# A change to a kernel

A Trainium2 kernel in raw Bass. Each change is traced through the code before it is run; then its result is given, and at the end why.

## The inputs

From the reference program:

~~~python
kernel_name = 'mk_adaln_attn_ffn_d1_seqx_r8_682e4a'
~~~

The reference program's inputs, by name, type and shape:

~~~text
x: float32 [4, 256, 256]
fside_BxSxS_0: float32 [4, 256, 256]
cond_512: float32 [4, 64]
L0_cond_w: float32 [256]
L0_cond_u: float32 [256]
L0_attn_w_qkv: float32 [768, 256]
L0_attn_b_qkv: float32 [768]
L0_attn_w_out: float32 [256, 256]
L0_attn_b_out: float32 [256]
L0_cond2_w: float32 [256]
L0_cond2_u: float32 [256]
L0_ffn_W_up: float32 [1024, 256]
L0_ffn_W_gate: float32 [1024, 256]
L0_ffn_W_down: float32 [256, 1024]
~~~

## The kernel

This version passes the check below. Parts that the changes do not touch are left out, as marked.

~~~python
import math
from contextlib import ExitStack
import concourse.bass as bass
from concourse import mybir
from concourse.alu_op_type import AluOpType as ALU
ACT = mybir.ActivationFunctionType
AX = mybir.AxisListType
F32 = mybir.dt.float32
F16 = mybir.dt.float16
BF16 = mybir.dt.bfloat16
P = 128
B, T, C = 4, 256, 256
TD = 64
H, HD = 16, 16
E = 1024
CT = C // P
QT = T // P
ET = E // P
EG = 2
NG = ET // EG
CW = CT * T
HP = H // 2
NJ = HP // CT
NT = 6
PAIR = 2 * HD
SOFTMAX_SCALE = HD ** -0.5
CLAMP = 30.0
EXP_CLAMP = math.exp(CLAMP)
DEN_MIN = 1e-8
QUANT_EPS = 1e-8
X_SCALE = 16.0
ROUND = 1.5 * 2 ** 23
MASKED = -1e30
STACK = 64
ROW_MAX = STACK - 1
HALF_ONES = 0x3C003C00
V_W, V_U, V_BQ, V_BK, V_BO, V_BV, V_COLS = 0, 4, 8, 10, 12, 14, 16
def build(nc, x_d, k_d, cond_d, vec_d, wqkv_d, wo_d, wup_d, wgate_d, wdown_d, out_d):
    with ExitStack() as ctx:
        def sb(name, shape, dt=F32):
            return ctx.enter_context(nc.sbuf_tensor(name, shape, dt))
        def sem(name):
            return ctx.enter_context(nc.semaphore(name))
# ... lines 44 to 67 left out
        extra = [sb(f"extra{c}", [P, 2, CW]) for c in range(2)]
        fwd = [sb(f"fwd{c}", [P, 2, CW]) for c in range(2)]
        bwd = [sb(f"bwd{c}", [P, 2, CW]) for c in range(2)]
# ... lines 71 to 96 left out
        wide = [ctx.enter_context(nc.psum_tensor(f"wide{i}", [P, 2, 512], F32)) for i in range(2)]
        attn_ps = ctx.enter_context(nc.psum_tensor("attn_ps", [P, QT, 512], F32))
        acc_ps = ctx.enter_context(nc.psum_tensor("acc_ps", [P, CT, T], F32))
        turn_ps = ctx.enter_context(nc.psum_tensor("turn_ps", [P, CT, T], F32))
# ... lines 101 to 113 left out
        prod_done = [sem(f"prod_done{c}") for c in range(2)]
        fwd_done = [sem(f"fwd_done{c}") for c in range(2)]
        bwd_done = [sem(f"bwd_done{c}") for c in range(2)]
        fwd_extra = [sem(f"fwd_extra{c}") for c in range(2)]
        sum_done = [sem(f"sum_done{c}") for c in range(2)]
# ... lines 119 to 123 left out
        numsig_done, wkv1_done, wkv2_done = (sem(n) for n in ("numsig_done", "wkv1_done", "wkv2_done"))
        qk_done, hi_done, lo_done = ([sem(f"{n}_{side}") for side in "qk"] for n in ("proj_done", "hi_done", "lo_done"))
        v_proj_done, v_copied, stack_ones, stack_in, max_row_in = (
            sem(n) for n in ("v_proj_done", "v_copied", "stack_ones", "stack_in", "max_row_in"))
        score_done, max_done, max_turned, neg_done, score_t_done, prob_done, av_done = (
            sem(n) for n in ("score_done", "max_done", "max_turned", "neg_done", "score_t_done",
                             "prob_done", "av_done"))
        rowlog_done, rowrec_done, heads_t_done, proj_done, x1_done = (
            sem(n) for n in ("rowlog_done", "rowrec_done", "heads_t_done", "proj_done", "x1_done"))
# ... lines 133 to 142 left out
        SPREAD = ((0, 0), (1, 0), (0, 1))
        def flat(ap):
            return ap.rearrange("p a b -> p (a b)")
        block = ctx.enter_context(nc.Block())
        @block.sync
        def _(sp):
            sp.dma_start(k_t[:, 0], k_d[:, 0]).then_inc(k_in0, 16)
            sp.dma_start(x_t[:, 0], x_d[:, 0]).then_inc(x_in0, 16)
            sp.dma_start(wqkv[:, :, :], wqkv_d).then_inc(wqkv_in, 16)
            sp.dma_start(k_t[:, 1:B], k_d[:, 1:B]).then_inc(k_in, 16)
            sp.dma_start(x_t[:, 1:B], x_d[:, 1:B]).then_inc(x_in, 16)
            for i, w_d in enumerate((wup_d, wgate_d, wdown_d)):
                sp.dma_start(w_raw[i][:, :], w_d).then_inc(w_in[i], 16)
            sp.dma_start(wo[:, :, :], wo_d).then_inc(wo_in, 16)
            sp.wait_ge(zeros_q, 2)
            for b in range(B):
                stack = stacks[b % 2]
                sp.wait_ge(stack_ones, b % 2 + 1)
                if b >= 2:
                    sp.wait_ge(score_t_done, NT * (b - 1))
                for side in (1, 0):
                    sp.wait_ge(hi_done[side], b + 1)
                    for r, parts in enumerate(SPREAD):
                        if parts[side] == 0:
                            sp.dma_start(stack[r::4, side, :, :], halves[:, side, 0, :, :]).then_inc(stack_in, 16)
                    sp.wait_ge(lo_done[side], b + 1)
                    for r, parts in enumerate(SPREAD):
                        if parts[side] == 1:
                            sp.dma_start(stack[r::4, side, :, :], halves[:, side, 1, :, :]).then_inc(stack_in, 16)
                sp.wait_ge(neg_done, b + 1)
                sp.dma_start(stack[ROW_MAX::STACK, 0, :, :], neg_max[:, :]).then_inc(max_row_in, 16)
                if b:
                    sp.wait_ge(y_done, b)
                    sp.dma_start(out_d[:, b - 1], x_t[:, b - 1]).then_inc(y_out_in, 16)
            sp.wait_ge(y_done, B)
            sp.dma_start(out_d[:, B - 1], x_t[:, B - 1]).then_inc(y_out_in, 16)
            sp.wait_ge(y_out_in, 16 * B)
        @block.gpsimd
        def _(pool):
            def values_of_keys(b):
                pool.wait_ge(ek_done, b + 1)
                nc.gpsimd.tensor_tensor(ek[b % 2][:, 0, :], ek[b % 2][:, 1, :], flat(k_t[:, b]),
                                        ALU.mult).then_inc(ekv_done, 1)
            def extra_products(c, b):
                pool.wait_ge(ex_done[c], b + 1)
                nc.gpsimd.tensor_tensor(extra[c][:, 0, :], extra[c][:, 1, :], flat(k_t[:, b]),
                                        ALU.mult).then_inc(prod_done[c], 1)
            def add_extra(c, b):
                pool.wait_ge(prod_done[c], b + 1)
                pool.wait_ge(fwd_done[c], 4 * b + 4)
                nc.gpsimd.tensor_tensor(fwd[c][:, :, :], fwd[c][:, :, :], extra[c][:, :, :],
                                        ALU.add).then_inc(fwd_extra[c], 1)
            def sums(c, b):
                pool.wait_ge(fwd_extra[c], b + 1)
                pool.wait_ge(bwd_done[c], 4 * b + 4)
                nc.gpsimd.tensor_tensor(fwd[c][:, :, :], fwd[c][:, :, :], bwd[c][:, :, :],
                                        ALU.add).then_inc(sum_done[c], 1)
            def gate_first(b):
                pool.wait_ge(sigx_done, b + 1)
                pool.wait_ge(sum_done[0], b + 1)
                nc.gpsimd.tensor_tensor(fwd[0][:, 0, :], fwd[0][:, 0, :], sig_x[:, b],
                                        ALU.mult).then_inc(numsig_done, 1)
            def bound_weights(i):
                pool.wait_ge(scaled_done, i + 1)
                nc.gpsimd.tensor_scalar(w_raw[i][:, :], w_raw[i][:, :], ROUND + 1.0, ROUND - 1.0,
                                        ALU.min, ALU.max).then_inc(round_done, 1)
            def low_hidden(b, g):
                pool.wait_ge(hidhi_done, NG * b + g + 1)
                if g >= 2:
                    pool.wait_ge(down_done, NG * b + g - 1)
                nc.gpsimd.tensor_tensor(hid_lo[:, g % 2], hid[:, g % 2], hid_hi[:, g % 2],
                                        ALU.subtract).then_inc(hidlo_done, 1)
            nc.gpsimd.memset(identity[:, :], 0.0).then_inc(blank, 1)
            nc.gpsimd.memset(mask_qk[:, :], 0.0).then_inc(blank, 1)
            nc.gpsimd.memset(mask_kq[:, :], 0.0).then_inc(blank, 1)
            nc.gpsimd.memset(ones[:, :], 1.0).then_inc(ident_made, 1)
            for i in range(2):
                nc.gpsimd.memset(stacks[i][:, 0].bitcast(mybir.dt.uint32), 0).then_inc(zeros_q, 1)
                nc.gpsimd.memset(stacks[i][:, 1].bitcast(mybir.dt.uint32), HALF_ONES).then_inc(stack_ones, 1)
            for c in range(2):
                nc.gpsimd.memset(bwd[c][:, :, T - 1::T], 0.0).then_inc(tails_zero, 1)
            nc.gpsimd.memset(v_pad[:, :, :], 0.0).then_inc(v_zeros, 1)
            nc.gpsimd.memset(ones_pad[:, 0:HD], 0.0).then_inc(v_ones, 1)
            nc.gpsimd.memset(ones_pad[:, HD:PAIR], 1.0).then_inc(v_ones, 1)
            nc.gpsimd.memset(ones_pad[:, PAIR:PAIR + HD], 0.0).then_inc(v_ones, 1)
            pool.wait_ge(blank, 3)
            nc.gpsimd.affine_select(out=identity[:, :], in_=identity[:, :], compare_op=ALU.not_equal, fill=1.0,
                                    base=0, pattern=[[-1, P]], channel_multiplier=1).then_inc(ident_made, 1)
            nc.gpsimd.affine_select(out=mask_qk[:, :], in_=mask_qk[:, :], compare_op=ALU.is_ge, fill=MASKED,
                                    base=0, pattern=[[-1, P]], channel_multiplier=1).then_inc(masks_made, 1)
            nc.gpsimd.affine_select(out=mask_kq[:, :], in_=mask_kq[:, :], compare_op=ALU.is_ge, fill=MASKED,
                                    base=0, pattern=[[1, P]], channel_multiplier=-1).then_inc(masks_made, 1)
            pool.wait_ge(ident_made, 2)
            nc.gpsimd.tensor_copy(identity_b[:, :], identity[:, :]).then_inc(ident_made, 1)
            pool.wait_ge(wkv1_done, 1)
            extra_products(1, 0)
            values_of_keys(1)
            extra_products(0, 1)
            add_extra(1, 0)
            sums(1, 0)
            for i in range(3):
                bound_weights(i)
            values_of_keys(2)
            for b in range(1, B):
                more = b + 1 < B
                if more:
                    extra_products(0, b + 1)
                extra_products(1, b)
                pool.wait_ge(x2lo_done, b)
                add_extra(1, b)
                if more:
                    add_extra(0, b + 1)
                low_hidden(b - 1, 0)
                if b + 2 < B:
                    values_of_keys(b + 2)
                low_hidden(b - 1, 1)
                if more:
                    gate_first(b + 1)
                low_hidden(b - 1, 2)
                low_hidden(b - 1, 3)
        @block.scalar
        def _(act):
            def log_and_exp():
                nc.scalar.preload_act_table_set("natural_log_exp_and_others")
            def key_exp(b):
                if b >= 2:
                    act.wait_ge(fwd_done[1], 4 * (b - 1))
                    act.wait_ge(bwd_done[1], 4 * (b - 1))
                nc.scalar.activation(ek[b % 2][:, 1, :], flat(k_t[:, b]), ACT.Exp).then_inc(ek_exp, 1)
            def extra_exp(c, b):
                if b:
                    act.wait_ge(fwd_extra[c], b)
                for ct in range(CT):
                    u = V_U + 2 * c + ct
                    ex = nc.scalar.activation(extra[c][:, 1, ct * T:(ct + 1) * T], k_t[:, b, ct, :], ACT.Exp,
                                              bias=vec[:, u:u + 1])
                ex.then_inc(ex_exp[c], 1)
            def first_reciprocal(c, b):
                act.wait_ge(den_done[c], b + 1)
                nc.scalar.activation(rec[c][:, :], fwd[c][:, 1, :], ACT.Ln).then_inc(log_done[c], 1)
                act.wait_ge(log_done[c], b + 1)
                nc.scalar.activation(rec[c][:, :], rec[c][:, :], ACT.Exp, scale=-1.0).then_inc(rec_done[c], 1)
            def sigmoid_x(b):
                nc.scalar.activation(sig_x[:, b, :], flat(x_t[:, b]), ACT.Exp, scale=-1.0).then_inc(negx_exp, 1)
                act.wait_ge(negx_exp, b + 1)
                nc.scalar.activation(sig_x[:, b, :], sig_x[:, b, :], ACT.Ln, bias=1.0).then_inc(x_log, 1)
                act.wait_ge(x_log, b + 1)
                nc.scalar.activation(sig_x[:, b, :], sig_x[:, b, :], ACT.Exp, scale=-1.0).then_inc(sigx_done, 1)
            def sigmoid_x_by_tanh(b):
                nc.scalar.activation(sig_x[:, b, :], flat(x_t[:, b]), ACT.Tanh, scale=0.5).then_inc(tanhx_done, 1)
                act.wait_ge(tanhx_done, b - 1)
                nc.scalar.activation(sig_x[:, b, :], sig_x[:, b, :], ACT.Copy, scale=0.5,
                                     bias=0.5).then_inc(sigx_done, 1)
            def high_halves(b, side):
                bias, bank = ((V_BQ, acc_ps), (V_BK, turn_ps))[side]
                act.wait_ge(qk_done[side], b + 1)
                if b:
                    act.wait_ge(stack_in, 32 * len(SPREAD) * b)
                for ct in range(CT):
                    hi = nc.scalar.activation(halves[:, side, 0, ct, :], bank[:, ct, :], ACT.Identity,
                                              bias=vec[:, bias + ct:bias + ct + 1])
                hi.then_inc(hi_done[side], 1)
            def copy_values(b):
                act.wait_ge(v_proj_done, b + 1)
                if not b:
                    act.wait_ge(v_zeros, 1)
                for kt in range(QT):
                    src = wide[1][:, 0, kt * C:(kt + 1) * C].rearrange("p (h d) -> p h d", h=H)
                    out = v_pad[:, kt, HD:].rearrange("p (h d) -> p h d", h=H)[:, :, 0:HD]
                    copied = nc.scalar.activation(out, src, ACT.Copy)
                copied.then_inc(v_copied, 1)
            def minus_maxima(b):
                act.wait_ge(max_turned, b + 1)
                nc.scalar.activation(neg_max[:, :], turn_ps[0:H, 0, :], ACT.Copy, scale=-1.0).then_inc(neg_done, 1)
            def exp_probs(b, j):
                act.wait_ge(score_t_done, NT * b + j + 1)
                nc.scalar.activation(probs[:, j, :], flat(wide[j % 2][:, :, :]), ACT.Exp,
                                     scale=SOFTMAX_SCALE).then_inc(prob_done, 1)
            def row_reciprocals(b):
                act.wait_ge(av_done, b + 1)
                nc.scalar.activation(row_rec[:, :], attn_ps[:, 1, :], ACT.Ln).then_inc(rowlog_done, 1)
                act.wait_ge(rowlog_done, b + 1)
                nc.scalar.activation(row_rec[:, :], row_rec[:, :], ACT.Exp, scale=-1.0).then_inc(rowrec_done, 1)
            def tanh_x1(b):
                act.wait_ge(x1_done, 2 * b + 2)
                nc.scalar.activation(x2[:, :], flat(x_t[:, b]), ACT.Tanh, scale=0.5).then_inc(tanh1_done, 1)
            def silu_up(b, e):
                act.wait_ge(ug_done, ET * b + e + 1)
                if e >= 2:
                    act.wait_ge(hid_done, ET * b + e - 1)
                nc.scalar.activation(silu[:, e % 2], attn_ps[:, e % 2, 0:T], ACT.Silu,
                                     scale=up_scale[:, 0:1]).then_inc(silu_done, 1)
            def high_hidden(b, g):
                act.wait_ge(hid_done, ET * b + EG * (g + 1))
                if g >= 2:
                    act.wait_ge(down_done, NG * b + g - 1)
                nc.scalar.activation(hid_hi[:, g % 2], hid[:, g % 2], ACT.Copy).then_inc(hidhi_done, 1)
# ... lines 340 to 368 left out
                    high_halves(0, 0)
            copy_values(0)
            def scale_weights(i):
                act.wait_ge(inv_done, 1)
                nc.scalar.activation(w_raw[i][:, :], w_raw[i][:, :], ACT.Copy,
                                     scale=w_inv[:, i:i + 1], bias=ROUND).then_inc(scaled_done, 1)
            def ternary_weights(i):
                act.wait_ge(round_done, i + 1)
                nc.scalar.activation(w_tern[i][:, :], w_raw[i][:, :], ACT.Copy, bias=-ROUND).then_inc(tern_done, 1)
            for b in range(B):
                more, f = b + 1 < B, b - 1
                if b:
                    row_reciprocals(f)
                    if b + 2 < B:
                        key_exp(b + 2)
                    copy_values(b)
                    nc.scalar.preload_act_table(ACT.Silu)
                    if more and b + 1 >= 2:
                        sigmoid_x_by_tanh(b + 1)
                    tanh_x1(f)
                    for e in range(ET):
                        silu_up(f, e)
                        if e % EG == 0 and e:
                            high_hidden(f, e // EG - 1)
                        if e == 5:
                            minus_maxima(b)
                    log_and_exp()
                    high_hidden(f, NG - 1)
                else:
                    for i in range(3):
                        scale_weights(i)
                    key_exp(2)
                    ternary_weights(0)
                    minus_maxima(0)
                    ternary_weights(1)
                    exp_probs(0, 0)
                    exp_probs(0, 1)
                    first_reciprocal(0, 1)
                    exp_probs(0, 2)
                    ternary_weights(2)
                    first_reciprocal(1, 0)
                    for j in range(3, NT):
                        exp_probs(0, j)
                    high_halves(1, 1)
                    high_halves(1, 0)
                if more and b:
                    first_reciprocal(0, b + 1)
                if b:
                    exp_probs(b, 0)
                    first_reciprocal(1, b)
                    for j in range(1, NT):
                        exp_probs(b, j)
                        if more and j in (2, 4):
                            high_halves(b + 1, 1 if j == 2 else 0)
                if b + 2 < B:
                    extra_exp(0, b + 2)
                if more:
                    extra_exp(1, b + 1)
            f = B - 1
            row_reciprocals(f)
            nc.scalar.preload_act_table(ACT.Silu)
            tanh_x1(f)
            for e in range(ET):
                silu_up(f, e)
                if e % EG == 0 and e:
                    high_hidden(f, e // EG - 1)
            high_hidden(f, NG - 1)
        @block.vector
        def _(dve):
            def clamp_keys(b):
                dve.wait_ge(ek_exp, b + 1)
                nc.vector.tensor_scalar(ek[b % 2][:, 1, :], ek[b % 2][:, 1, :], EXP_CLAMP, None,
                                        ALU.min).then_inc(ek_done, 1)
            def clamp_extra(c, b):
                dve.wait_ge(ex_exp[c], b + 1)
                nc.vector.tensor_scalar(extra[c][:, 1, :], extra[c][:, 1, :], EXP_CLAMP, None,
                                        ALU.min).then_inc(ex_done[c], 1)
            def scan_ready(b, half):
                if half:
                    dve.wait_ge(ek_done, b + 1)
                else:
                    dve.wait_ge(ekv_done, b + 1)
            def forward(c, b, half):
                if b:
                    dve.wait_ge((wkv1_done, wkv2_done)[c], b)
                scan_ready(b, half)
                for ct in range(CT):
                    d = decay[:, 2 * c + ct, b, :].broadcast_to([P, T])
                    nc.vector.tensor_tensor_scan(fwd[c][:, half, ct * T:(ct + 1) * T], d,
                                                 ek[b % 2][:, half, ct * T:(ct + 1) * T], 0.0,
                                                 ALU.mult, ALU.add).then_inc(fwd_done[c], 1)
            def backward(c, b, half):
                scan_ready(b, half)
                for ct in range(CT):
                    d = decay[:, 2 * c + ct, b, :].broadcast_to([P, T - 1])
                    lo, hi = ct * T, (ct + 1) * T
                    after, at = slice(hi - 1, lo, -1), slice(hi - 2, lo - 1 if lo else None, -1)
                    nc.vector.tensor_tensor_scan(bwd[c][:, half, at], ek[b % 2][:, half, after], d, 0.0,
                                                 ALU.add, ALU.mult).then_inc(bwd_done[c], 1)
            def sums(c, b):
                dve.wait_ge(fwd_extra[c], b + 1)
                dve.wait_ge(bwd_done[c], 4 * b + 4)
                nc.vector.tensor_tensor(fwd[c][:, :, :], fwd[c][:, :, :], bwd[c][:, :, :],
                                        ALU.add).then_inc(sum_done[c], 1)
            def bound_denominator(c, b):
                dve.wait_ge(sum_done[c], b + 1)
                nc.vector.tensor_scalar(fwd[c][:, 1, :], fwd[c][:, 1, :], DEN_MIN, None,
                                        ALU.max).then_inc(den_done[c], 1)
            def refine(c, b):
                dve.wait_ge(rec_done[c], b + 1)
                nc.vector.tensor_tensor(err[c][:, :], fwd[c][:, 1, :], rec[c][:, :],
                                        ALU.mult).then_inc(err_done[c], 1)
                dve.wait_ge(err_done[c], b + 1)
                nc.vector.scalar_tensor_tensor(err[c][:, :], err[c][:, :], 2.0, rec[c][:, :],
                                               ALU.subtract, ALU.mult).then_inc(recn_done[c], 1)
            def first_wkv(b):
                dve.wait_ge(recn_done[0], b + 1)
                dve.wait_ge(numsig_done, b + 1)
                if b:
                    dve.wait_ge(v_proj_done, b)
                nc.vector.scalar_tensor_tensor(flat(wkv1[:, :, :]), fwd[0][:, 0, :], gain[:, 0, b, :], err[0][:, :],
                                               ALU.mult, ALU.mult).then_inc(wkv1_done, 1)
            def second_wkv(b):
                dve.wait_ge(recn_done[1], b + 1)
                nc.vector.scalar_tensor_tensor(wkv2[:, b, :], fwd[1][:, 0, :], gain[:, 1, b, :], err[1][:, :],
                                               ALU.mult, ALU.mult).then_inc(wkv2_done, 1)
            def low_halves(b, side):
                bias, bank = ((V_BQ, acc_ps), (V_BK, turn_ps))[side]
                dve.wait_ge(hi_done[side], b + 1)
                if b:
                    dve.wait_ge(stack_in, 32 * len(SPREAD) * b)
                for ct in range(CT):
                    lo = nc.vector.scalar_tensor_tensor(
                        halves[:, side, 1, ct, :], bank[:, ct, :], vec[:, bias + ct:bias + ct + 1],
                        halves[:, side, 0, ct, :], ALU.add, ALU.subtract)
                lo.then_inc(lo_done[side], 1)
            def maxima(b, j):
                if j == 0 and b:
                    dve.wait_ge(max_turned, b)
                dve.wait_ge(score_done, NT * b + j + 1)
                if j < 2:
                    qt, pair0, per = 0, 4 * j, 4
                else:
                    qt, pair0, per = 1, 2 * (j - 2), 2
                out = row_max[:, qt, :].rearrange("p (a q) -> p a q", a=2)[:, :, pair0:pair0 + per]
                src = wide[j % 2][:, :, :].rearrange("p a (q k) -> p a q k", q=per)
                nc.vector.tensor_reduce(out, src, AX.X, ALU.max).then_inc(max_done, 1)
            def normalize(b):
                dve.wait_ge(rowrec_done, b + 1)
                nc.vector.tensor_tensor(flat(heads_t[:, :, :]), attn_ps[:, 0, :], row_rec[:, :],
                                        ALU.mult).then_inc(heads_t_done, 1)
            def residual(b):
                dve.wait_ge(proj_done, b + 1)
                for ct in range(CT):
                    nc.vector.scalar_tensor_tensor(x_t[:, b, ct, :], acc_ps[:, ct, :],
                                                   bo_v[:, ct:ct + 1], x_t[:, b, ct, :],
                                                   ALU.add, ALU.add).then_inc(x1_done, 1)
            def ffn_input(b):
                dve.wait_ge(tanh1_done, b + 1)
                dve.wait_ge(wkv2_done, b + 1)
                nc.vector.scalar_tensor_tensor(flat(x2_hi[:, :, :]), x2[:, :], 1.0, wkv2[:, b, :],
                                               ALU.add, ALU.mult).then_inc(x2hi_done, 1)
                dve.wait_ge(x2hi_done, b + 1)
                nc.vector.scalar_tensor_tensor(x2[:, :], x2[:, :], 1.0, wkv2[:, b, :],
                                               ALU.add, ALU.mult).then_inc(x2_done, 1)
                dve.wait_ge(x2_done, b + 1)
                nc.vector.tensor_tensor(flat(x2_lo[:, :, :]), x2[:, :], flat(x2_hi[:, :, :]),
                                        ALU.subtract).then_inc(x2lo_done, 1)
            def gate(b, e):
                dve.wait_ge(silu_done, ET * b + e + 1)
                g = e // EG
                if g >= 2 and e % EG == 0:
                    dve.wait_ge(hidlo_done, NG * b + g - 1)
                nc.vector.tensor_tensor(hid[:, g % 2, e % EG], silu[:, e % 2], attn_ps[:, e % 2, T:2 * T],
                                        ALU.mult).then_inc(hid_done, 1)
            def finish(b):
                dve.wait_ge(down_done, NG * (b + 1))
                nc.vector.scalar_tensor_tensor(flat(x_t[:, b]), flat(acc_ps[:, :, :]), out_scale[:, 0:1],
                                               flat(x_t[:, b]), ALU.mult, ALU.add).then_inc(y_done, 1)
            def first_gate(b):
                for half in (1, 0):
                    if half == 0 or b == 0:
                        forward(0, b, half)
                    backward(0, b, half)
                    dve.wait_ge(fwd_done[0], 4 * b + (2 if half else 4))
                    dve.wait_ge(prod_done[0], b + 1)
                    with_extra, summed = (den_extra, den_sum) if half else (fwd_extra[0], sum_done[0])
                    nc.vector.tensor_tensor(fwd[0][:, half, :], fwd[0][:, half, :], extra[0][:, half, :],
                                            ALU.add).then_inc(with_extra, 1)
                    dve.wait_ge(with_extra, b + 1)
                    dve.wait_ge(bwd_done[0], 4 * b + (2 if half else 4))
                    nc.vector.tensor_tensor(fwd[0][:, half, :], fwd[0][:, half, :], bwd[0][:, half, :],
                                            ALU.add).then_inc(summed, 1)
                    dve.wait_ge(summed, b + 1)
                    if half:
                        nc.vector.tensor_scalar(fwd[0][:, 1, :], fwd[0][:, 1, :], DEN_MIN, None,
                                                ALU.max).then_inc(den_done[0], 1)
                refine(0, b)
                dve.wait_ge(sigx_done, b + 1)
                nc.vector.tensor_tensor(fwd[0][:, 0, :], fwd[0][:, 0, :], sig_x[:, b],
                                        ALU.mult).then_inc(numsig_done, 1)
                first_wkv(b)
            clamp_keys(0)
            dve.wait_ge(ek_done, 1)
            nc.vector.tensor_tensor(ek[0][:, 0, :], ek[0][:, 1, :], flat(k_t[:, 0]), ALU.mult).then_inc(ekv_done, 1)
            clamp_extra(0, 0)
            dve.wait_ge(cond_in, 16)
            nc.vector.tensor_reduce(tsum[:, :], cond_b[:, :, :], AX.X, ALU.add).then_inc(tsum_done, 1)
            dve.wait_ge(ex_done[0], 1)
            nc.vector.tensor_tensor(extra[0][:, 0, :], extra[0][:, 1, :], flat(k_t[:, 0]),
                                    ALU.mult).then_inc(prod_done[0], 1)
            dve.wait_ge(expt_done, 1)
            nc.vector.tensor_scalar(exp_t[:, :], exp_t[:, :], 1.0, None, ALU.add).then_inc(tfsum_done, 1)
            dve.wait_ge(tfsum_done, 1)
            nc.vector.reciprocal(tf[:, :], exp_t[:, :]).then_inc(tf_done, 1)
            dve.wait_ge(tf_done, 1)
            nc.vector.tensor_scalar(half_tf[:, :], tf[:, :], 0.5, 0.5, ALU.mult, ALU.add).then_inc(half_done, 1)
            nc.vector.tensor_scalar(gain[:, 0, :, 0], tf[:, :], -0.2, -0.8, ALU.mult, ALU.add).then_inc(gain_done, 1)
            nc.vector.tensor_scalar(gain[:, 1, :, 0], tf[:, :], -0.1 * X_SCALE, -0.4 * X_SCALE,
                                    ALU.mult, ALU.add).then_inc(gain_done, 1)
            dve.wait_ge(half_done, 1)
            dve.wait_ge(decayw_done, 1)
            for i in range(4):
                nc.vector.tensor_scalar(decay[:, i, :, 0], half_tf[:, :], decay_w[:, i:i + 1], None,
                                        ALU.mult).then_inc(decay_done, 1)
            dve.wait_ge(decay_done, 4)
            dve.wait_ge(gain_done, 2)
            dve.wait_ge(tails_zero, 2)
            first_gate(0)
            for half in (1, 0):
                if half:
                    clamp_extra(1, 0)
                    clamp_keys(1)
                backward(1, 0, half)
                low_halves(0, half)
                forward(1, 0, half)
            clamp_extra(0, 1)
            for b in range(B):
                more, f = b + 1 < B, b - 1
                if b:
                    normalize(f)
                    if more:
                        forward(0, b + 1, 0)
                        backward(0, b + 1, 0)
                    residual(f)
                    if b + 2 < B:
                        clamp_keys(b + 2)
                    ffn_input(f)
                    maxima(b, 0)
                    maxima(b, 1)
                    gate(f, 0)
                    gate(f, 1)
                    maxima(b, 2)
                    gate(f, 2)
                    maxima(b, 3)
                    gate(f, 3)
                    maxima(b, 4)
                    gate(f, 4)
                    maxima(b, 5)
                    sums(1, b)
                    gate(f, 5)
                    bound_denominator(1, b)
                    if more:
                        sums(0, b + 1)
                    gate(f, 6)
                    if more:
                        bound_denominator(0, b + 1)
                    gate(f, 7)
                else:
                    dve.wait_ge(abs_total, 1)
                    nc.vector.tensor_scalar(w_scale[:, :], acc_ps[:, 0, 0:3], 1.0 / (C * E), QUANT_EPS,
                                            ALU.mult, ALU.add).then_inc(scale_done, 1)
                    dve.wait_ge(scale_done, 1)
                    nc.vector.reciprocal(w_inv[:, :], w_scale[:, :]).then_inc(inv_done, 1)
                    nc.vector.tensor_scalar(up_scale[:, :], w_scale[:, 0:1], 1.0 / X_SCALE, None,
                                            ALU.mult).then_inc(scale_done, 1)
                    nc.vector.tensor_tensor(gd_scale[:, :], w_scale[:, 1:2], w_scale[:, 2:3],
                                            ALU.mult).then_inc(scale_done, 1)
                    dve.wait_ge(scale_done, 3)
                    nc.vector.tensor_scalar(out_scale[:, :], gd_scale[:, :], 1.0 / X_SCALE, None,
                                            ALU.mult).then_inc(scale_done, 1)
                    for j in range(NT):
                        maxima(0, j)
                        if j == 0:
                            forward(0, 1, 1)
                    dve.wait_ge(bo_total, 1)
                    nc.vector.tensor_tensor(bo_v[:, :], acc_ps[:, 1, 0:2], vec[:, V_BO:V_BO + 2],
                                            ALU.add).then_inc(bo_done, 1)
                    bound_denominator(1, 0)
                    first_gate(1)
                    clamp_keys(2)
                    dve.wait_ge(scale_done, 4)
                    dve.wait_ge(bo_done, 1)
                if more:
                    for half in (1, 0):
                        backward(1, b + 1, half)
                    if b:
                        refine(0, b + 1)
                        first_wkv(b + 1)
                if b:
                    finish(f)
                refine(1, b)
                second_wkv(b)
                if more:
                    forward(1, b + 1, 1)
                    low_halves(b + 1, 1)
                    forward(1, b + 1, 0)
                    if not b:
                        low_halves(b + 1, 0)
                if b + 2 < B:
                    forward(0, b + 2, 1)
                    backward(0, b + 2, 1)
                if more:
                    if b:
                        low_halves(b + 1, 0)
                    if b + 2 < B:
                        clamp_extra(0, b + 2)
                    clamp_extra(1, b + 1)
            f = B - 1
            normalize(f)
            residual(f)
            ffn_input(f)
            for g in range(NG):
                for e in range(EG):
                    gate(f, EG * g + e)
                    if e == 0 and g:
                        dve.wait_ge(hidhi_done, NG * f + g)
# ... lines 696 to 704 left out
        def _(pe):
            def queries_or_keys(b, side):
                bank = (acc_ps, turn_ps)[side]
                if side == 1:
                    pe.wait_ge(wkv1_done, b + 1)
                if side == 0 and b > 1:
                    pe.wait_ge(y_done, b - 1)
                if side == 0 and b == 1:
                    pe.wait_ge(bo_done, 1)
                if side == 1 and b:
                    pe.wait_ge(neg_done, b)
                for et in range(CT):
                    for dt in range(CT):
                        at = side * C + et * P
                        mm = nc.tensor.matmul(bank[:, et, :], wqkv[:, dt, at:at + P],
                                              wkv1[:, dt, :], start=(et == 0 and dt == 0),
                                              stop=(dt == CT - 1), skip_group_check=True)
                mm.then_inc(qk_done[side], 1)
            def values(b):
                if b:
                    pe.wait_ge(prob_done, NT * b)
                for kt in range(QT):
                    for dt in range(CT):
                        mm = nc.tensor.matmul(wide[1][:, 0, kt * C:(kt + 1) * C], wkv1[:, dt, kt * P:(kt + 1) * P],
                                              wqkv[:, dt, 2 * C:3 * C], start=(kt == 0 and dt == 0),
                                              stop=(dt == CT - 1), skip_group_check=True)
                mm.then_inc(v_proj_done, 1)
            def keep_busy(n, bank):
                for _ in range(n):
                    nc.tensor.matmul(bank, identity_b[:, :],
                                     mask_kq[:, :].unsqueeze(1).broadcast_to([P, 4, P]), start=True, stop=True)
# ... lines 736 to 763 left out
            def rows(b, side, a, pair, n, lo, hi):
                return stacks[b % 2][STACK * a:STACK * a + n, side, pair, lo:hi]
            def scores(b, j):
                if j == 0:
                    pe.wait_ge(stack_in, 32 * len(SPREAD) * (b + 1))
                if j == 1:
                    pe.wait_ge(v_copied, b + 1)
                if j >= 2:
                    pe.wait_ge(max_done, NT * b + j - 1)
                pair0, per, width = (4 * j, 4, P) if j < 2 else (2 * (j - 2), 2, T)
                q0 = 0 if j < 2 else P
                tile = wide[j % 2][:, :, :].rearrange("p a (q k) -> p a q k", q=per)
                for a in range(2):
                    nc.tensor.matmul(tile[:, a, :, width - P:width], identity_b[:, :],
                                     mask_qk[:, :].unsqueeze(1).broadcast_to([P, per, P]),
                                     start=True, stop=False, skip_group_check=True)
                for i in range(per):
                    for a in range(2):
                        mm = nc.tensor.matmul(tile[:, a, i, :], rows(b, 0, a, pair0 + i, ROW_MAX, q0, q0 + P),
                                              rows(b, 1, a, pair0 + i, ROW_MAX, 0, width),
                                              start=False, stop=True, skip_group_check=True)
                mm.then_inc(score_done, 1)
            def turn_maxima(b):
                pe.wait_ge(max_done, NT * b + NT)
                for qt in range(QT):
                    mm = nc.tensor.transpose(turn_ps[0:H, 0, qt * P:(qt + 1) * P], row_max[:, qt, :],
                                             identity[:, :])
                mm.then_inc(max_turned, 1)
            def score_t(b, j):
                pair0, per, k0, width = (2 * j, 2, 0, T) if j < 4 else (4 * (j - 4), 4, P, P)
                if j == 0:
                    pe.wait_ge(max_row_in, 16 * (b + 1))
                if j >= 2:
                    pe.wait_ge(prob_done, NT * b + j - 1)
                tile = wide[j % 2][:, :, :].rearrange("p a (s q) -> p a s q", s=per)
                for a in range(2):
                    nc.tensor.matmul(tile[:, a, :, 0:P], identity_b[:, :],
                                     mask_kq[:, :].unsqueeze(1).broadcast_to([P, per, P]),
                                     start=True, stop=False, skip_group_check=True)
                for i in range(per):
                    for a in range(2):
                        mm = nc.tensor.matmul(tile[:, a, i, :],
                                              rows(b, 1, a, pair0 + i, STACK, k0, k0 + P),
                                              rows(b, 0, a, pair0 + i, STACK, T - width, T),
                                              start=False, stop=True, skip_group_check=True)
                mm.then_inc(score_t_done, 1)
            def weigh(b, j):
                if j == 0:
                    pe.wait_ge(v_copied, b + 1)
                    if b:
                        pe.wait_ge(hid_done, ET * b)
                pe.wait_ge(prob_done, NT * b + j + 1)
                per, kt, q0 = (2, 0, 0) if j < 4 else (4, 1, P)
                prob = probs[:, j, :].rearrange("p (a s q) -> p a s q", a=2, s=per)
                for first in range(0, 2 * per, 4):
                    for what in range(2):
                        for i in range(first, first + 4):
                            h = (4 * j if j < 4 else 8 * (j - 4)) + i
                            lo, ct, second = 32 * (i % 4), h // 8, h // 4 % 2
                            at = PAIR * h + HD * (1 - second)
                            left = (v_pad[:, kt, at:at + PAIR] if what == 0
                                    else ones_pad[:, HD * (1 - second):HD * (1 - second) + PAIR])
                            mm = nc.tensor.matmul(attn_ps[lo:lo + 32, what, ct * T + q0:(ct + 1) * T], left,
                                                  prob[:, i % 2, i // 2, :], start=(j == 0),
                                                  stop=(second == 1 and (j >= 4 or q0 == 0)),
                                                  skip_group_check=True)
                if j == NT - 1:
                    mm.then_inc(av_done, 1)
            def project(b):
                pe.wait_ge(heads_t_done, b + 1)
                for et in range(CT):
                    for dt in range(CT):
                        mm = nc.tensor.matmul(acc_ps[:, et, :], wo[:, dt, et * P:(et + 1) * P], heads_t[:, dt, :],
                                              start=(et == 0 and dt == 0), stop=(dt == CT - 1),
                                              skip_group_check=True)
                mm.then_inc(proj_done, 1)
            pe.wait_ge(ident_made, 1)
            pe.wait_ge(den_done[0], 1)
            for _ in range(12):
                nc.tensor.matmul(wide[0][:, 0, 0:P], ones[:, :], ones[:, :], start=True, stop=True)
            pe.wait_ge(wqkv_in, 16)
            queries_or_keys(0, 1)
            queries_or_keys(0, 0)
# ... lines 847 to 850 left out
            for b in range(B):
                more, f = b + 1 < B, b - 1
                if b:
                    values(b)
# ... lines 855 to 858 left out
                    up_gate(f, 1)
                    scores(b, 2)
                    up_gate(f, 2)
                    scores(b, 3)
                    up_gate(f, 3)
                    scores(b, 4)
                    up_gate(f, 4)
                    scores(b, 5)
                    down(f, 0)
                    up_gate(f, 5)
                    turn_maxima(b)
                    up_gate(f, 6)
                    down(f, 1)
                    up_gate(f, 7)
                    down(f, 2)
                else:
                    pe.wait_ge(abs_done, 3)
                    pe.wait_ge(lo_done[0], 1)
                    nc.tensor.matmul(acc_ps[:, 0, 0:3], ones[:, :], abs_sum[:, :], start=True,
                                     stop=True).then_inc(abs_total, 1)
                    pe.wait_ge(wo_in, 16)
                    pe.wait_ge(inv_done, 1)
                    for et in range(CT):
                        for dt in range(CT):
                            mm = nc.tensor.matmul(acc_ps[:, 1, et:et + 1], wo[:, dt, et * P:(et + 1) * P],
                                                  vec[:, V_BV + dt:V_BV + dt + 1], start=(dt == 0),
                                                  stop=(dt == CT - 1), skip_group_check=True)
                    mm.then_inc(bo_total, 1)
                    for j in range(NT):
                        scores(0, j)
                    turn_maxima(0)
                    for j in range(NT):
                        score_t(0, j)
                        if j >= 1:
                            weigh(0, j - 1)
                    queries_or_keys(1, 1)
                    weigh(0, NT - 1)
                    queries_or_keys(1, 0)
                    pe.wait_ge(tern_done, 3)
                    continue
                score_t(b, 0)
                score_t(b, 1)
                down(f, 3)
                score_t(b, 2)
                weigh(b, 0)
                score_t(b, 3)
                if more:
                    queries_or_keys(b + 1, 1)
                weigh(b, 1)
                score_t(b, 4)
                weigh(b, 2)
                if more:
                    queries_or_keys(b + 1, 0)
                score_t(b, 5)
                weigh(b, 3)
                weigh(b, 4)
                weigh(b, 5)
            f = B - 1
            keep_busy(9, wide[1][:, 1, :])
# ... lines 918 to 925 left out
def kernel(x, fside_BxSxS_0, cond_512, L0_cond_w, L0_cond_u, L0_attn_w_qkv, L0_attn_b_qkv, L0_attn_w_out,
# ... lines 927 to 930 left out
    def tiles_first(a):
        a = np.asarray(a)
        return np.ascontiguousarray(a.reshape(a.shape[0] // P, P, -1).transpose(1, 0, 2))
    def tokens(a):
        return np.ascontiguousarray(np.asarray(a).reshape(B, T, CT, P).transpose(3, 0, 2, 1))
# ... lines 936 to 954 left out
    aps = [nc.dram_tensor(n, a.shape, mybir.dt.from_np(a.dtype), kind="ExternalInput").ap()
           for n, a in arrays.items()]
    out = nc.dram_tensor("out_d", (P, B, CT, T), F32, kind="ExternalOutput").ap()
# ... lines 958 to 962 left out
~~~

## The check

Each version is built for the chip and then run in the instruction-level simulator with its race detector on. The run must end, and the outputs must be finite and agree with the reference within bounds. A version can fail by a data race, a semaphore race, a deadlock, NaN or inf, wrong values, a read of memory that it has not written, or a refusal by the build. The simulator fills memory that was never written with NaN and refuses most reads of bytes that still belong to an earlier tile.

## Change 1, to the kernel above

~~~diff
--- before.py
+++ after.py
@@ -192,11 +192,6 @@
                 pool.wait_ge(fwd_done[c], 4 * b + 4)
                 nc.gpsimd.tensor_tensor(fwd[c][:, :, :], fwd[c][:, :, :], extra[c][:, :, :],
                                         ALU.add).then_inc(fwd_extra[c], 1)
-            def sums(c, b):
-                pool.wait_ge(fwd_extra[c], b + 1)
-                pool.wait_ge(bwd_done[c], 4 * b + 4)
-                nc.gpsimd.tensor_tensor(fwd[c][:, :, :], fwd[c][:, :, :], bwd[c][:, :, :],
-                                        ALU.add).then_inc(sum_done[c], 1)
             def gate_first(b):
                 pool.wait_ge(sigx_done, b + 1)
                 pool.wait_ge(sum_done[0], b + 1)
@@ -234,12 +229,12 @@
                                     base=0, pattern=[[1, P]], channel_multiplier=-1).then_inc(masks_made, 1)
             pool.wait_ge(ident_made, 2)
             nc.gpsimd.tensor_copy(identity_b[:, :], identity[:, :]).then_inc(ident_made, 1)
-            pool.wait_ge(wkv1_done, 1)
+            pool.wait_ge(hi_done[1], 1)
             extra_products(1, 0)
+            pool.wait_ge(hi_done[0], 1)
             values_of_keys(1)
+            pool.wait_ge(score_done, 1)
             extra_products(0, 1)
-            add_extra(1, 0)
-            sums(1, 0)
             for i in range(3):
                 bound_weights(i)
             values_of_keys(2)
@@ -249,16 +244,16 @@
                     extra_products(0, b + 1)
                 extra_products(1, b)
                 pool.wait_ge(x2lo_done, b)
-                add_extra(1, b)
                 if more:
                     add_extra(0, b + 1)
+                add_extra(1, b)
                 low_hidden(b - 1, 0)
                 if b + 2 < B:
                     values_of_keys(b + 2)
                 low_hidden(b - 1, 1)
+                low_hidden(b - 1, 2)
                 if more:
                     gate_first(b + 1)
-                low_hidden(b - 1, 2)
                 low_hidden(b - 1, 3)
         @block.scalar
         def _(act):
@@ -378,7 +373,8 @@
             for b in range(B):
                 more, f = b + 1 < B, b - 1
                 if b:
-                    row_reciprocals(f)
+                    if b > 1:
+                        row_reciprocals(f)
                     if b + 2 < B:
                         key_exp(b + 2)
                     copy_values(b)
@@ -395,9 +391,10 @@
                     log_and_exp()
                     high_hidden(f, NG - 1)
                 else:
-                    for i in range(3):
-                        scale_weights(i)
+                    scale_weights(0)
                     key_exp(2)
+                    scale_weights(1)
+                    scale_weights(2)
                     ternary_weights(0)
                     minus_maxima(0)
                     ternary_weights(1)
@@ -409,12 +406,13 @@
                     first_reciprocal(1, 0)
                     for j in range(3, NT):
                         exp_probs(0, j)
+                    row_reciprocals(0)
                     high_halves(1, 1)
                     high_halves(1, 0)
-                if more and b:
-                    first_reciprocal(0, b + 1)
                 if b:
                     exp_probs(b, 0)
+                    if more:
+                        first_reciprocal(0, b + 1)
                     first_reciprocal(1, b)
                     for j in range(1, NT):
                         exp_probs(b, j)
@@ -547,8 +545,7 @@
                                                flat(x_t[:, b]), ALU.mult, ALU.add).then_inc(y_done, 1)
             def first_gate(b):
                 for half in (1, 0):
-                    if half == 0 or b == 0:
-                        forward(0, b, half)
+                    forward(0, b, half)
                     backward(0, b, half)
                     dve.wait_ge(fwd_done[0], 4 * b + (2 if half else 4))
                     dve.wait_ge(prod_done[0], b + 1)
@@ -595,18 +592,20 @@
             dve.wait_ge(gain_done, 2)
             dve.wait_ge(tails_zero, 2)
             first_gate(0)
+            clamp_extra(1, 0)
+            clamp_keys(1)
             for half in (1, 0):
-                if half:
-                    clamp_extra(1, 0)
-                    clamp_keys(1)
                 backward(1, 0, half)
-                low_halves(0, half)
+            low_halves(0, 1)
+            clamp_extra(0, 1)
+            low_halves(0, 0)
+            for half in (1, 0):
                 forward(1, 0, half)
-            clamp_extra(0, 1)
             for b in range(B):
                 more, f = b + 1 < B, b - 1
                 if b:
-                    normalize(f)
+                    if b > 1:
+                        normalize(f)
                     if more:
                         forward(0, b + 1, 0)
                         backward(0, b + 1, 0)
@@ -615,8 +614,8 @@
                         clamp_keys(b + 2)
                     ffn_input(f)
                     maxima(b, 0)
+                    gate(f, 0)
                     maxima(b, 1)
-                    gate(f, 0)
                     gate(f, 1)
                     maxima(b, 2)
                     gate(f, 2)
@@ -625,15 +624,15 @@
                     maxima(b, 4)
                     gate(f, 4)
                     maxima(b, 5)
-                    sums(1, b)
-                    gate(f, 5)
-                    bound_denominator(1, b)
                     if more:
                         sums(0, b + 1)
-                    gate(f, 6)
+                    gate(f, 5)
                     if more:
                         bound_denominator(0, b + 1)
+                    gate(f, 6)
+                    sums(1, b)
                     gate(f, 7)
+                    bound_denominator(1, b)
                 else:
                     dve.wait_ge(abs_total, 1)
                     nc.vector.tensor_scalar(w_scale[:, :], acc_ps[:, 0, 0:3], 1.0 / (C * E), QUANT_EPS,
@@ -649,14 +648,18 @@
                                             ALU.mult).then_inc(scale_done, 1)
                     for j in range(NT):
                         maxima(0, j)
-                        if j == 0:
-                            forward(0, 1, 1)
+                        if j == 2:
+                            clamp_keys(2)
                     dve.wait_ge(bo_total, 1)
                     nc.vector.tensor_tensor(bo_v[:, :], acc_ps[:, 1, 0:2], vec[:, V_BO:V_BO + 2],
                                             ALU.add).then_inc(bo_done, 1)
+                    first_gate(1)
+                    dve.wait_ge(prod_done[1], 1)
+                    dve.wait_ge(fwd_done[1], 4)
+                    nc.vector.tensor_tensor(fwd[1][:, :, :], fwd[1][:, :, :], extra[1][:, :, :],
+                                            ALU.add).then_inc(fwd_extra[1], 1)
+                    sums(1, 0)
                     bound_denominator(1, 0)
-                    first_gate(1)
-                    clamp_keys(2)
                     dve.wait_ge(scale_done, 4)
                     dve.wait_ge(bo_done, 1)
                 if more:
@@ -669,6 +672,8 @@
                     finish(f)
                 refine(1, b)
                 second_wkv(b)
+                if not b:
+                    normalize(0)
                 if more:
                     forward(1, b + 1, 1)
                     low_halves(b + 1, 1)
@@ -831,6 +836,8 @@
                     mm.then_inc(av_done, 1)
             def project(b):
                 pe.wait_ge(heads_t_done, b + 1)
+                if b + 1 < B:
+                    pe.wait_ge(lo_done[0], b + 2)
                 for et in range(CT):
                     for dt in range(CT):
                         mm = nc.tensor.matmul(acc_ps[:, et, :], wo[:, dt, et * P:(et + 1) * P], heads_t[:, dt, :],
@@ -876,6 +883,11 @@
                     pe.wait_ge(lo_done[0], 1)
                     nc.tensor.matmul(acc_ps[:, 0, 0:3], ones[:, :], abs_sum[:, :], start=True,
                                      stop=True).then_inc(abs_total, 1)
+                    keep_busy(3, attn_ps[:, 1, :])
+                    for j in range(NT):
+                        scores(0, j)
+                        keep_busy(1, attn_ps[:, 1, :])
+                    turn_maxima(0)
                     pe.wait_ge(wo_in, 16)
                     pe.wait_ge(inv_done, 1)
                     for et in range(CT):
@@ -884,15 +896,13 @@
                                                   vec[:, V_BV + dt:V_BV + dt + 1], start=(dt == 0),
                                                   stop=(dt == CT - 1), skip_group_check=True)
                     mm.then_inc(bo_total, 1)
-                    for j in range(NT):
-                        scores(0, j)
-                    turn_maxima(0)
+                    keep_busy(5, attn_ps[:, 1, :])
                     for j in range(NT):
                         score_t(0, j)
                         if j >= 1:
                             weigh(0, j - 1)
+                    weigh(0, NT - 1)
                     queries_or_keys(1, 1)
-                    weigh(0, NT - 1)
                     queries_or_keys(1, 0)
                     pe.wait_ge(tern_done, 3)
                     continue
~~~

### Trace

1. The hunks in order.
- Pool: `sums` removed. `wait_ge(wkv1_done, 1)` becomes `hi_done[1]`, `hi_done[0]` and `score_done` waits. `add_extra(1, 0)` and `sums(1, 0)` are removed.
- Pool loop: `add_extra(0, b + 1)` goes first, and `low_hidden(b - 1, 2)` goes before `gate_first(b + 1)`.
- ACT: `row_reciprocals(0)` moves to trip 0, `key_exp(2)` goes between the scalings, and `first_reciprocal(0, b + 1)` goes after `exp_probs(b, 0)`.
- DVE: `first_gate` always runs `forward`. The prologue is reordered and `normalize(0)` moves to trip 0. Gates and sums are reordered, `clamp_keys(2)` moves to j == 2, and there is a new `fwd[1] + extra[1]` add followed by `sums(1, 0)`.
- PE: `project` gains a `lo_done[0]` wait. `keep_busy` writes `attn_ps[:, 1, :]`, the bo matmuls follow `turn_maxima(0)`, and `weigh(0, 5)` precedes `queries_or_keys(1, 1)`.

2. Pool prologue: can the new waits close a cycle? `hi_done[1]` and `hi_done[0]` come from ACT after PE's `queries_or_keys(0, ...)`, which need `wkv1_done` 1. That comes from `first_gate(0)`, whose products DVE makes itself. `score_done` 1 needs `stack_in` 96 (six DMAs of 16), hence both `low_halves(0, ...)`. Before those, DVE needs `ex_exp[1]` 1, `ek_exp` 2, `ekv_done` 1 and `ex_exp[0]` 2. The first three increments of `ekv_done`'s chain for batch 0 are DVE's own. `extra_exp(0, 1)` waits for `fwd_extra[0]` 1, also DVE's. Its call stands in left-out ACT lines, which cannot be checked. No printed link returns to a Pool instruction behind these waits.

3. Removed `wkv1_done` wait: what did it protect? `extra_products(0, 1)` overwrites `extra[0][:, 0]`, read by `first_gate(0)`. `pool.wait_ge(ex_done[c], b + 1)` with value 2 is met by `clamp_extra(0, 1)`, which DVE issues after `first_gate(0)` finished its adds. `ek[1][:, 0]` has no earlier reader.

4. `clamp_keys(2)` at j == 2. ACT reaches `key_exp(2)` after `scale_weights(0)`, which needs `inv_done` 1, already produced before `maxima`. `key_exp(2)` overwrites `ek[0][:, 1]` after `fwd_done[1]` 4 and `bwd_done[1]` 4, the last scans of batch 0. Batch 1 lives in `ek[1]`, so `first_gate(1)` is not disturbed. `values_of_keys(2)` waits for `ek_done` 3, later on DVE than every batch-0 read of `ek[0][:, 0]`.

5. `first_gate(1)` counts. `fwd_done[0]` is 4 after batch 0. `forward(0, 1, 1)` makes it 6, matching `4 * b + 2`; half 0 makes it 8. `bwd_done[0]` goes 6, 8 likewise. The removed `forward(0, 1, 1)` at j == 0 is exactly replaced, so no double scan. `ekv_done` 2 and `prod_done[0]` 2 come from Pool, whose waits up to there are all met once `score_done` is 1. `first_wkv(1)` waits for `v_proj_done` 1; the call of `values(0)` is unseen, though the unchanged wait needs it too.

6. New add on `fwd[1]`. Its inputs are closed by `prod_done[1]` 1 and `fwd_done[1]` 4. Then `sums(1, 0)` waits for `fwd_extra[1]` 1 and `bwd_done[1]` 4, and `bound_denominator` for `sum_done[1]` 1. The Trainium skill's VectorE page warns that a same-engine read after write is not safe without a semaphore; each of these has one. Is `fwd_extra[1]` now raised by two unordered engines? DVE gives 1; Pool's `add_extra(1, 1)` waits for `fwd_done[1]` 8, raised by DVE scans issued later. They are ordered. `extra_exp(1, 1)` waits for `fwd_extra[1]` 1 before overwriting `extra[1][:, 1]`, and Pool's read of it is covered through `prod_done[1]`.

7. `keep_busy` on attn bank 1. `[P, 512]` fp32 is 2 KiB, one bank; operand shapes match the tail call `wide[1][:, 1, :]`. Does it spoil the denominators? `weigh(0, 0)` has `start=(j == 0)` and writes lo = 0, 32, 64, 96, so all four quadrants' bits are cleared and columns 0:256 overwritten. At j = 2, ct = 1 columns 256:512 find clear bits and overwrite, per the skill's PSUM page. No ACT or DVE read of attn bank 1 is printed before `av_done` 1. Are masks ready? No printed PE wait covers `masks_made`; it would stand in lines 847 to 850 and `scores` already needs masks there. That wait's value for `mask_kq` is unseen.

8. The bo matmuls. They write `acc_ps[:, 1, 0:2]` after `inv_done` 1, which follows DVE's read of `acc_ps[:, 0, 0:3]`. DVE waits for `bo_total` after `maxima(0, 5)`; PE needs `max_done` 6 for `turn_maxima(0)` first. That direction is consistent. `queries_or_keys(1, 0)` waits for `bo_done` 1.

9. Early softmax finish. PE: `weigh(0, 5)` gives `av_done` 1. ACT: `row_reciprocals(0)` follows `exp_probs(0, 5)`. ACT before that needs `den_done[0]` 2 and `den_done[1]` 1, both produced by DVE before its `normalize(0)`. DVE `refine(1, 0)` needs `rec_done[1]` 1, earlier on ACT. No cycle. Could PE overwrite attn before these reads? `project(0)` waits for `heads_t_done` 1, which implies the Ln read and the normalize read. Lines 855 to 858 and `up_gate` are left out, but weights-path attn writes depend on `x2` made after `project`.

10. Moving `normalize(0)` before `low_halves(1, 0)` drops an implied order: `project(0)` overwrites `acc_ps`, which holds batch 1 queries. The new `pe.wait_ge(lo_done[0], b + 2)` asks for 2, raised by `low_halves(1, 0)` at the end of DVE trip 0, which itself waits for `hi_done[0]` 2. `project(1)` asks 3 (trip 1), `project(2)` asks 4 (trip 2); `project(3)` skips it. All are reachable and there is no overshoot.

11. Middle trip b = 1. DVE: `sums(0, 2)` needs `fwd_extra[0]` 3. Pool's `add_extra(0, 2)` needs `fwd_done[0]` 12: `forward(0, 2, 1)` in trip 0 and half 0 at trip 1's start. `add_extra(1, 1)` needs `fwd_done[1]` 8, already made. `low_hidden(0, 2)` needs `hidhi_done` 3 and `down_done` 1; `hidhi` 3 needs `gate(0, 5)`, after `sums(0, 2)`, which does not need it. `gate_first(2)` is needed by `first_wkv(2)` only, after gate 7. ACT: `exp_probs(1, 0)` before `first_reciprocal(0, 2)` needs `score_t(1, 0)`, after `down(0, 2)`, whose inputs come from gates 4 and 5, ACT and Pool `low_hidden(0, 2)`. None of them waits for the reciprocal. `down` is left out.

12. Last trip b = 3: `more` is false, so `sums(1, 3)` after gate 6 needs only `fwd_extra[1]` 4 and `bwd_done[1]` 16. Both are available.

13. Reuse of `row_rec` and `heads_t`: the second writes follow `av_done` 2. `weigh(1, 0)` waits for `hid_done` 8, later on DVE than `normalize(0)`, and PE has then issued `project(0)`. Table sets: trip 0's Ln and Exp stand before `preload_act_table(ACT.Silu)`.

14. No fault was found. The riskiest access is `project(0)` overwriting `acc_ps` now that `normalize(0)` runs early; `pe.wait_ge(lo_done[0], b + 2)` closes it. Remaining doubt lies in the left-out lines around mask waits and the ACT prologue. The forecast is a pass.

Verdict before the run: it passes the check (chance of passing: 88 in 100).

### Result

The version passed the check. It also gave the right result on a Trainium2 chip.

## Why change 1 passed

A near version failed with a data race:

~~~text
PsumBankConflict: PSUM bank conflict (core 0): Activation READ(acc_ps) and the earlier PE WRITE(acc_ps) both use PSUM bank 6, partitions 0-31, and nothing orders them: the earlier instruction is PE instruction #213 and engine Activation is only synchronized with PE instructions through #205.
Prior Instruction I-1367 :  PE Matmult out=[dt.float32@acc_ps_set+256:[[512, 128], [1, 256]]] in=[dt.float32@heads_t_set+256:[[512, 128], [1, 256]], dt.float32@wo_set+384:[[512, 128], [1, 128]]] start_tensor_calc=False stop_tensor_calc=True tile_size=(128, 128) tile_position=(0, 0)  update:S[proj_done]++1
[cut]
~~~

From that version to this one:

~~~diff
--- before.py
+++ after.py
@@ -837,4 +837,6 @@
             def project(b):
                 pe.wait_ge(heads_t_done, b + 1)
+                if b + 1 < B:
+                    pe.wait_ge(lo_done[0], b + 2)
                 for et in range(CT):
                     for dt in range(CT):
~~~

The weakest place is `acc_ps`, PSUM bank 6. `queries_or_keys(1, 0)` puts batch 1's queries there, ACT's `high_halves(1, 0)` and DVE's `low_halves(1, 0)` read them, and `project(0)` then overwrites the bank. Before the change `normalize(0)` came in DVE's trip 1, after `low_halves(1, 0)`, so `heads_t_done` 1 implied both reads. Now it comes in trip 0, ahead of `low_halves(1, 0)`, and no longer does.

In the passing version `pe.wait_ge(lo_done[0], b + 2)` asks for 2. `low_halves(1, 0)` gives that, after its own wait for `hi_done[0]` 2, so both reads have completed.

The near version differs only by lacking this wait. Its message names an ACT read of `acc_ps` against the PE matmul that updates `proj_done`, the last matmul of `project`. The batch is not named. Likely it is `project(0)` against `high_halves(1, 0)`, because for later batches `normalize(b)` still follows `low_halves(b + 1, 0)` on DVE.

The deciding rule is that two engines may not touch one PSUM bank and quadrant unordered. The message enforces it, and the Trainium skill's PSUM page says the chip raises `PSUM_COLLISION` and may return wrong data when such accesses coincide. The near version is not run on a chip.

The trace in hindsight. The forecast was right. Step 10 decided it: it found the order lost by moving `normalize(0)` and the wait that restores it. Step 2 is false where it says "The first three increments of `ekv_done`'s chain for batch 0 are DVE's own": batch 0 has one `ekv_done` increment, made by DVE's prologue multiply. The conclusion stands. Steps 2, 5, 7, 9 and 11 leaned partly on left-out lines: the ACT prologue, the `values(0)` call, the mask waits, `up_gate` and `down`. The pass settles in the simulator that these neither deadlock nor race in this version; the chip run shows a right result there.

To carry over. When a producer such as `normalize(0)` moves earlier on its engine, list the reads that its semaphore used to imply were finished, and check that the consumer overwriting a shared PSUM bank is still ordered after those reads, for example by a wait of its own that implies them.
